# A change to a kernel

A Trainium2 kernel in Tile. Each change is traced through the code before it is run; then its result is given, and at the end why.

## The inputs

From the reference program:

~~~python
kernel_name = 'mk_adj_seq_d4_adj_256_b119c5'
~~~

The reference program's inputs, by name, type and shape:

~~~text
x: float32 [3327, 256]
adj: int32 [3327, 3327]
L0_gnn_Wt: float32 [64, 256]
L0_gnn_bt: float32 [64]
L0_gnn_Wa: float32 [1, 64]
L0_gnn_ba: float32 [1]
L0_gnn_Wp: float32 [256, 64]
L0_gnn_bp: float32 [256]
L0_gnn_gamma: float32 [256]
L0_gnn_beta: float32 [256]
L1_gnn_w_qkv: float32 [256, 768]
L1_gnn_w_proj: float32 [256, 256]
L1_gnn_b_proj: float32 [256]
L1_gnn_w1: float32 [256, 1024]
L1_gnn_b1: float32 [1024]
L1_gnn_w2: float32 [1024, 256]
L1_gnn_b2: float32 [256]
L1_gnn_g1: float32 [256]
L1_gnn_be1: float32 [256]
L1_gnn_g2: float32 [256]
L1_gnn_be2: float32 [256]
L2_gnn_w_qkv: float32 [256, 768]
L2_gnn_w_proj: float32 [256, 256]
L2_gnn_b_proj: float32 [256]
L2_gnn_w1: float32 [256, 1024]
L2_gnn_b1: float32 [1024]
L2_gnn_w2: float32 [1024, 256]
L2_gnn_b2: float32 [256]
L2_gnn_g1: float32 [256]
L2_gnn_be1: float32 [256]
L2_gnn_g2: float32 [256]
L2_gnn_be2: float32 [256]
L3_gnn_w_qkv: float32 [256, 768]
L3_gnn_w_proj: float32 [256, 256]
L3_gnn_b_proj: float32 [256]
L3_gnn_w1: float32 [256, 1024]
L3_gnn_b1: float32 [1024]
L3_gnn_w2: float32 [1024, 256]
L3_gnn_b2: float32 [256]
L3_gnn_g1: float32 [256]
L3_gnn_be1: float32 [256]
L3_gnn_g2: float32 [256]
L3_gnn_be2: float32 [256]
~~~

## The kernel

This version passes the check below. Parts that the changes do not touch are left out, as marked.

~~~python
from contextlib import ExitStack
import concourse.bass as bass
import concourse.tile as tile
from concourse import mybir
from concourse.masks import make_identity
from concourse._compat import with_exitstack
FP = mybir.dt.float32
BF = mybir.dt.bfloat16
I32 = mybir.dt.int32
U32 = mybir.dt.uint32
AF = mybir.ActivationFunctionType
ALU = mybir.AluOpType
AX = mybir.AxisListType
PSUM = bass.MemoryType.PSUM
DRAM = bass.MemoryType.DRAM
P = 128
N = 3327
D = 256
HEADS = 8
HD = D // HEADS
FF = 1024
H0 = 64
LAYERS = (1, 2, 3)
EPS = 1e-5
NEG0 = -9000000000000000.0
NEG = -1e30
SCALE = HD ** -0.5
NB = (N + P - 1) // P
NP = NB * P
LAST = N - (NB - 1) * P
ROWS = [P] * (NB - 1) + [LAST]
GROUPS = [list(range(g, min(g + 4, NB))) for g in range(0, NB, 4)]
FIN = [list(range(a, z)) for a, z in ((0, 4), (4, 8), (8, 12), (12, 16), (16, 20), (20, 23), (23, 25), (25, 26))]
CAPS = [34, 23, 22, 21, 20, 19, 19, 18, 18, 17, 17, 17, 16, 16, 15, 15, 15, 14, 14, 13, 13, 12, 12, 11, 10, 9]
LW = 40
BINS = 64
SEGS = 13
SEGW = 256
CAND = SEGS * 8
NODE = 2 * D + CAND + 1
KVW = 2 * D + 1
SLW = 2 * D + 16
SG = 4
SLOTS = 12
AHEAD = 3
NODES = 4
EARLY = 3
FH = FF // P // 2
ORDER = list(range(NB - 2, -1, -1)) + [NB - 1]
CHUNKS = [ORDER[k:k + 2][::-1] for k in range(0, NB - 2, 2)] + [[0], [NB - 1]]
@with_exitstack
def kernel_body(ctx: ExitStack, tc: tile.TileContext, ins, out: bass.AP):
    nc = tc.nc
    def wt(L, name):
        return ins[f"L{L}_gnn_{name}"]
    const = ctx.enter_context(tc.tile_pool(name="const", bufs=1))
    dram = ctx.enter_context(tc.tile_pool(name="dram", bufs=1, space=DRAM))
    small = ctx.enter_context(tc.tile_pool(name="small", bufs=4))
    ident = const.tile([P, P], FP, name="ident")
    make_identity(nc, ident)
    ident_bf = const.tile([P, P], BF, name="ident_bf")
    nc.vector.tensor_copy(ident_bf, ident)
    ones = const.tile([P, P], FP, name="ones")
    nc.vector.memset(ones, 1.0)
    zeros_bf = const.tile([1, 2 * P], BF, name="zeros_bf")
    nc.vector.memset(zeros_bf, 0.0)
    mhalf = const.tile([P, 4], FP, name="mhalf")
    nc.vector.memset(mhalf, -0.5)
    kv_dr = {L: dram.tile([NP, KVW if L == 1 else 2 * D], FP, name=f"kv{L}") for L in LAYERS}
    node_dr = dram.tile([NP, NODE], FP, name="node")
    cand_dr = dram.tile([NP, CAND + 1], FP, name="cand")
    q_dr = {L: dram.tile([P, NB, D], FP, name=f"q{L}") for L in LAYERS[1:]}
    perm = const.tile([P, NB], U32, name="perm")
    pv = const.tile([P, 3, 16], FP, name="pv")
    pf = const.tile([P, NB], FP, name="permf")
    lists = ctx.enter_context(tc.tile_pool(name="lists", bufs=1))
    idx = lists.tile([P, NB, LW], U32, name="idx")
    bias = lists.tile([P, NB, LW], FP, name="bias")
    found = lists.tile([P, NB, 2], FP, name="found")
    segb = lists.tile([P, SEGS, 8], FP, name="segb")
    for s in range(SEGS):
        nc.gpsimd.memset(segb[:, s, :], float(s * SEGW))
    wq_pool = ctx.enter_context(tc.tile_pool(name="wq", bufs=1))
    def load_wq(L):
        t = wq_pool.tile([P, 2, 3 * D], FP, tag="wq", name=f"wq{L}")
        nc.scalar.dma_start(t, wt(L, "w_qkv").rearrange("(c p) n -> p c n", p=P))
        return t
    brow = const.tile([6, D], FP, name="brow")
    b3 = const.tile([6, 3, D], BF, name="b3")
    bsum = const.tile([3, 6, D], BF, name="bsum")
    ones3 = const.tile([3, P], BF, name="ones3")
    nc.vector.memset(ones3, 1.0)
    def bias_rows():
        for k in range(3):
            nc.vector.tensor_copy(b3[:, k, :], brow)
            if k < 2:
                nc.vector.tensor_sub(brow, brow, b3[:, k, :])
        for k in range(3):
            nc.sync.dma_start(bsum[k:k + 1, :, :], b3[:, k, :])
    def variances(views, name):
        n = len(views)
        mv = small.tile([P, 4, 2], FP, tag="mv", name=f"mv_{name}")
        for j, v in enumerate(views):
            st = small.tile([P, 6], FP, tag="st", name=f"st_{name}_{j}")
            nc.vector.bn_stats(st, v)
            nc.vector.bn_aggr(mv[:, j, :], st)
        r = small.tile([P, 4], FP, tag="rsig", name=f"rsig_{name}")
        nc.vector.tensor_scalar(r[:, :n], mv[:, :n, 1], EPS, None, ALU.add)
        return mv, r
    def powers(r, n):
        nc.gpsimd.tensor_tensor(r[:, :n], r[:, :n], mhalf[:, :n], ALU.pow)
    def moments(views, name):
        mv, r = variances(views, name)
        powers(r, len(views))
        return mv, r
    def normed(pool, views, mv, rs, name):
        n = len(views)
        nm = small.tile([P, 4], FP, tag="nmu", name=f"nmu_{name}")
        nc.vector.scalar_tensor_tensor(nm[:, :n], mv[:, :n, 0], -1.0, rs[:, :n], ALU.mult, ALU.mult)
        xns = []
        for j, v in enumerate(views):
            xn = pool.tile([P, D], FP, tag="xn", name=f"xn_{name}_{j}")
            nc.scalar.activation(xn, v, AF.Identity, bias=nm[:, j:j + 1], scale=rs[:, j:j + 1])
            xns.append(xn)
        return xns
    def turned(psum, dst, xns, gain, shift, name):
        pb = psum(f"pn_{name}").rearrange("p (c r) -> p c r", c=2)
        w = len(xns) * P
        for j, xn in enumerate(xns):
            for c in range(2):
                nc.tensor.transpose(pb[:, c, j * P:(j + 1) * P], xn[:, c * P:(c + 1) * P], ident)
        for c in range(2):
            nc.scalar.activation(dst[:, c, :w], pb[:, c, :w], AF.Identity,
                                 bias=shift[:, c:c + 1], scale=gain[:, c:c + 1])
    def norm_T(pool, psum, dst, views, gain, shift, name):
        mv, rs = moments(views, name)
        for j0 in range(0, len(views), 2):
            js = slice(j0, min(j0 + 2, len(views)))
            xns = normed(pool, views[js], mv[:, js, :], rs[:, js], f"{name}_{j0}")
            turned(psum, dst[:, :, j0 * P:], xns, gain, shift, f"{name}_{j0}")
    def gains(L, k):
        return pv[:, L - 1, 4 * k:4 * k + 2], pv[:, L - 1, 4 * k + 2:4 * k + 4]
    def qkv_rows(pool, psum, wq, hT, L, name):
        pk = psum(f"pk_{name}")
        for c in range(2):
            nc.tensor.matmul(pk, hT[:, c, :], wq[:, c, D:], start=(c == 0), stop=(c == 1))
        kv = pool.tile([P, 2 * D], FP, tag="kv", name=f"kvr_{name}")
        nc.scalar.copy(kv, pk)
        pq = psum(f"pq_{name}")
        for c in range(2):
            nc.tensor.matmul(pq[:, :D], hT[:, c, :], wq[:, c, :D], start=(c == 0), stop=(c == 1))
        q = pool.tile([P, D], FP, tag="qr", name=f"qr_{name}")
        nc.scalar.copy(q, pq[:, :D])
        return kv, q
    nodes_ = {}
    def node_rows(b):
        if b not in nodes_:
            nodes_[b] = lists.tile([P, NODE], FP, tag="node", bufs=NODES, name=f"node_{b}")
        nc.gpsimd.indirect_dma_start(
            out=nodes_[b], out_offset=None, in_=node_dr[:, :],
            in_offset=bass.IndirectOffsetOnAxis(ap=perm[:, b:b + 1], axis=0))
    def node_cand(b):
        nodes_[b] = lists.tile([P, NODE], FP, tag="node", bufs=NODES, name=f"node_{b}")
        nc.gpsimd.indirect_dma_start(
            out=nodes_[b][:, 2 * D:], out_offset=None, in_=cand_dr[:, :],
            in_offset=bass.IndirectOffsetOnAxis(ap=perm[:, b:b + 1], axis=0))
    def node_list(b):
# ... lines 168 to 171 left out
        cg = lists.tile([P, CAND], FP, tag="cg", bufs=2, name=f"cg_{b}")
        nc.vector.scalar_tensor_tensor(cg, cd, 0.0, segb.rearrange("p s k -> p (s k)"), ALU.is_gt, ALU.mult)
        nc.vector.tensor_add(cg, cg, cd)
        ls = lists.tile([P, LW], FP, tag="ls", bufs=2, name=f"ls_{b}")
        for k in range(nr):
            nc.vector.max(out=ls[:, 8 * k:8 * k + 8], in_=cg)
            if k < nr - 1:
                nc.vector.match_replace(out=cg, in_to_replace=ls[:, 8 * k:8 * k + 8], in_values=cg, imm_value=0.0)
        em = lists.tile([P, LW], FP, tag="em", bufs=2, name=f"em_{b}")
        own = lists.tile([P, 1], FP, tag="own", bufs=1, name=f"own_{b}")
# ... lines 182 to 188 left out
    with ExitStack() as st:
        l0 = st.enter_context(tc.tile_pool(name="l0", bufs=1))
        l0w = st.enter_context(tc.tile_pool(name="l0w", bufs=2))
        ps_t = st.enter_context(tc.tile_pool(name="ps_t", bufs=2, space=PSUM))
        ps_a = st.enter_context(tc.tile_pool(name="ps_a", bufs=2, space=PSUM))
        ps_g = st.enter_context(tc.tile_pool(name="ps_g", bufs=4, space=PSUM))
        def big(name):
            return ps_g.tile([P, 512], FP, tag="g", name=name)
        x0 = l0.tile([P, NB, D], FP, name="x0")
        wt_raw = l0.tile([H0, D], FP, name="wt_raw")
        nc.scalar.dma_start(wt_raw, ins["L0_gnn_Wt"])
        wp_raw = l0.tile([P, 2, H0], FP, name="wp_raw")
        nc.scalar.dma_start(wp_raw, ins["L0_gnn_Wp"].rearrange("(c p) h -> p c h", p=P))
        nrow = 3 * D + 2 * H0 + 1
        row = l0w.tile([1, nrow], FP, tag="aT", bufs=3, name="row")
        o = 0
        for name, n in (("gamma", D), ("beta", D), ("bp", D), ("bt", H0), ("Wa", H0), ("ba", 1)):
            src = ins[f"L0_gnn_{name}"]
            nc.scalar.dma_start(row[:, o:o + n], src if len(src.shape) == 2 else src[None, :])
            o += n
        nc.vector.memset(x0[96:P, NB - 1, :], 0.0)
        for g, blocks in enumerate(GROUPS):
            full = [i for i in blocks if ROWS[i] == P]
            nc.sync.dma_start(x0[:, full[0]:full[0] + len(full), :],
                              ins["x"][full[0] * P:(full[-1] + 1) * P, :].rearrange("(k p) d -> p k d", p=P))
        for p0, p1 in ((0, 112), (112, LAST)):
            nc.sync.dma_start(x0[p0:p1, NB - 1, :], ins["x"][(NB - 1) * P + p0:(NB - 1) * P + p1, :])
        a32s, abfs = {}, {}
        def load(i):
            a32s[i] = l0w.tile([P, N], I32, tag="a32", bufs=3, name=f"a32_{i}")
            r = ROWS[i]
            for p0, p1 in (((0, P),) if r == P else ((0, 112), (112, r))):
                nc.sync.dma_start(a32s[i][p0:p1], ins["adj"][i * P + p0:i * P + p1, :])
        def cast(i):
            r = ROWS[i]
            abfs[i] = l0w.tile([P, NP], BF, tag="abf", bufs=3, name=f"abf_{i}")
            nc.gpsimd.memset(abfs[i][:, N:], 0.0)
            if r < P:
                nc.gpsimd.memset(abfs[i][96:P, :], 0.0)
            nc.scalar.copy(abfs[i][:r, :N], a32s.pop(i)[:r])
# ... lines 229 to 231 left out
        cols = l0.tile([P, P], FP, name="cols")
# ... lines 233 to 243 left out
        it_i = l0.tile([P, P], I32, name="it_i")
        nc.gpsimd.iota(it_i, pattern=[[1, P]], base=0, channel_multiplier=0)
        it = l0.tile([P, P], FP, name="it")
        nc.vector.tensor_copy(it, it_i)
        pid_i = l0.tile([P, 1], I32, name="pid_i")
        nc.gpsimd.iota(pid_i, pattern=[[0, 1]], base=0, channel_multiplier=1)
        pid = l0.tile([P, 1], FP, name="pid")
        nc.vector.tensor_copy(pid, pid_i)
        tri = l0.tile([P, P], BF, name="tri")
        nc.vector.tensor_scalar(tri, it, pid, None, ALU.is_gt)
        low = l0.tile([BINS, BINS], FP, name="low")
        nc.vector.tensor_scalar(low, it[:BINS, :BINS], pid[:BINS], None, ALU.is_lt)
        ones_bf = l0.tile([P, P], BF, name="ones_bf")
        nc.vector.memset(ones_bf, 1.0)
        num = l0.tile([P, SEGS, SEGW], BF, name="num")
# ... lines 259 to 262 left out
        oh = l0.tile([P, NB, BINS], BF, name="oh")
        r1 = l0.tile([P, NB], FP, name="r1")
        seen = l0.tile([P, BINS], BF, name="seen")
        nc.gpsimd.memset(seen, 0.0)
        wtT = l0.tile([P, 2, H0], FP, name="wtT")
        wpT = l0.tile([H0, D], FP, name="wpT")
# ... lines 269 to 274 left out
        rowb = l0.tile([P, nrow], FP, name="rowb")
# ... lines 276 to 284 left out
        h_sb = l0w.tile([P, NB, H0], FP, tag="aT", bufs=3, name="h_sb")
        rest = l0w.tile([P, NB, H0], FP, tag="aT", bufs=3, name="h_rest")
        hs = l0.tile([P, NB, 3 * H0 + 1], BF, name="hs")
        nc.vector.memset(hs[:, :, 3 * H0:], 1.0)
        PAIRS = [list(range(b, b + 2)) for b in range(0, NB, 2)]
        xTs = {}
        def x_turned(m):
            xTs[m] = l0w.tile([P, 2, 2 * P], FP, tag="hT0", name=f"xT_{m}")
            pb = big(f"px_{m}").rearrange("p (c r) -> p c r", c=2)
            for j, i in enumerate(PAIRS[m]):
                for c in range(2):
                    nc.tensor.transpose(pb[:, c, j * P:(j + 1) * P], x0[:, i, c * P:(c + 1) * P], ident)
            nc.scalar.copy(xTs[m], pb)
        def h_rows(m):
# ... lines 299 to 305 left out
            nc.vector.tensor_add(h_sb[:, bs, :], ph[:, :2 * H0].rearrange("p (b h) -> p b h", b=2),
                                 bt_b[:, None, :].to_broadcast([P, 2, H0]))
            if m % 2 == 0 and m < len(PAIRS) - 1:
                return
            bs = slice(2 * m - 2 * (m % 2), 2 * m + 2)
# ... lines 311 to 314 left out
            nc.vector.tensor_copy(hs[:, bs, 2 * H0:3 * H0], rest[:, bs])
        for m in range(len(PAIRS)):
            x_turned(m)
            h_rows(m)
        allb = [P, NB, H0]
        nc.vector.tensor_mul(rest, h_sb, wa_b[:, None, :].to_broadcast(allb))
        s = l0.tile([P, NB], FP, name="s")
        nc.vector.tensor_reduce(s, rest, AX.X, ALU.add)
        nc.vector.tensor_scalar(s, s, ba_b, None, ALU.add)
        nc.vector.scalar_tensor_tensor(s, s, 0.2, s, ALU.mult, ALU.max)
        ph = big("phsum")
        for i in range(NB):
            r = ROWS[i]
            nc.tensor.matmul(ph[:, :H0], ones[:r, :], h_sb[:r, i, :], start=(i == 0), stop=(i == NB - 1))
        hsum = l0.tile([P, H0], FP, name="hsum")
# ... lines 330 to 332 left out
        def finish(f):
            blocks = FIN[f]
            n = len(blocks)
            b0 = blocks[0]
            acc = accs.pop(f)
            def sv(name):
                t = l0w.tile([P, 4], FP, tag=name, name=f"{name}_{f}")
                return t[:, :n]
            dc = small.tile([P, 4], FP, tag="dc", name=f"dc_{f}")
# ... lines 342 to 363 left out
            hn = l0w.tile([P, 4, H0], FP, tag="hn", name=f"hn_{f}")[:, :n]
# ... lines 365 to 375 left out
            t = l0w.tile([P, 4, BINS], FP, tag="t3", name=f"cnt_{f}")
# ... lines 377 to 385 left out
            t3 = l0w.tile([P, 4, H0], FP, tag="t3", name=f"t3_{f}")[:, :n]
# ... lines 387 to 395 left out
            nT = l0w.tile([H0, 4 * P], FP, tag="nT", bufs=1, name=f"nT_{f}")
# ... lines 397 to 399 left out
            for j0 in range(0, n, 2):
                m = min(2, n - j0)
                ps = big(f"pp_{f}_{j0}").rearrange("p (b d) -> p b d", d=D)
                for j in range(j0, j0 + m):
                    nc.tensor.matmul(ps[:, j - j0, :], nT[:, j * P:(j + 1) * P], wpT, start=True, stop=True)
                pps.append((j0, m, ps))
            yield
            for j0, m, ps in pps:
# ... lines 408 to 414 left out
            nm = small.tile([P, 4], FP, tag="nmu", name=f"nm0_{f}")
# ... lines 416 to 428 left out
            for j0 in range(0, n, 2):
# ... lines 430 to 432 left out
                hT = l0w.tile([P, 2, 2 * P], FP, tag="hT0", name=f"hT0_{f}_{j0}")
                turned(big, hT, xns, *gains(1, 0), f"q1_{f}_{j0}")
                yield
                for j in range(len(xns)):
                    i = b0 + j0 + j
                    kv, q = qkv_rows(l0w, big, wq1, hT[:, :, j * P:(j + 1) * P], 1, f"1_{i}")
# ... lines 439 to 442 left out
        def order():
            pc = big("pc_tot")
            nc.tensor.matmul(pc[:BINS, :P], seen, ones_bf, start=True, stop=True)
            cnt = l0.tile([BINS, P], FP, name="cntc")
            nc.vector.tensor_copy(cnt, pc[:BINS, :P])
            pb = big("pc_base")
            nc.tensor.matmul(pb[:, :BINS], cnt, low, start=True, stop=True)
            base = l0.tile([P, BINS], FP, name="base")
            nc.vector.tensor_copy(base, pb[:, :BINS])
            rest = l0w.tile([P, NB, BINS], FP, tag="aT", bufs=3, name="o_base")
            nc.vector.tensor_mul(rest, oh, base[:, None, :].to_broadcast([P, NB, BINS]))
            rank = l0.tile([P, NB], FP, name="rank")
            nc.vector.tensor_reduce(rank, rest, AX.X, ALU.add)
            nc.vector.tensor_add(rank, rank, r1)
            nc.sync.dma_start(kv_dr[1][:, 2 * D:KVW].rearrange("(k p) o -> p (k o)", p=P), rank)
            yield
            rk_i = l0.tile([P, 2, NB], I32, name="rk_i")
            nc.vector.tensor_copy(rk_i[:, 0, :], rank)
            nc.vector.tensor_scalar(rk_i[:, 1, :], rk_i[:, 0, :], 7, None, ALU.arith_shift_right)
            nc.vector.tensor_scalar(rk_i[:, 0, :], rk_i[:, 0, :], P - 1, None, ALU.bitwise_and)
            rk = l0.tile([P, 2, NB], FP, name="rk")
            nc.vector.tensor_copy(rk, rk_i)
            one_hi = l0.tile([P, NB, NB], BF, name="one_hi")
            nc.vector.tensor_tensor(one_hi, rk[:, 1, :, None].to_broadcast([P, NB, NB]),
                                    it[:, None, :NB].to_broadcast([P, NB, NB]), ALU.is_equal)
            ids = l0.tile([P, NB, 2, NB], BF, name="ids")
            nc.vector.tensor_scalar(ids[:, :, 0, :], one_hi, pid, None, ALU.mult)
            nc.vector.tensor_tensor(ids[:, :, 1, :], one_hi, it[:, :NB, None].to_broadcast([P, NB, NB]), ALU.mult)
            yield
            one_lo = l0w.tile([P, NB, P], BF, tag="aT", bufs=3, name="one_lo")
            pp = big("pp_perm")
            half = NB // 2
            for k0 in range(0, NB, half):
                bs = slice(k0, k0 + half)
                nc.vector.tensor_tensor(one_lo[:, bs], rk[:, 0, bs, None].to_broadcast([P, half, P]),
                                        it[:, None, :].to_broadcast([P, half, P]), ALU.is_equal)
                for k in range(k0, k0 + half):
                    nc.tensor.matmul(pp[:, :2 * NB], one_lo[:, k, :], ids[:, k, :, :].rearrange("p a b -> p (a b)"),
                                     start=(k == 0), stop=(k == NB - 1))
                yield
            lo_sb = l0.tile([P, 2, NB], FP, name="lo_sb")
            nc.vector.tensor_copy(lo_sb, pp[:, :2 * NB].rearrange("p (a b) -> p a b", a=2))
            nc.vector.scalar_tensor_tensor(pf, lo_sb[:, 1, :], float(P), lo_sb[:, 0, :], ALU.mult, ALU.add)
            nc.vector.tensor_copy(perm, pf)
            for b in ORDER[:EARLY]:
                node_cand(b)
            yield
            yield
            for b in ORDER[:EARLY]:
                node_list(b)
                yield
        under = []
        def steps(k):
            for _ in range(k):
                for e in list(under):
                    if next(e, 0) == 0:
                        under.remove(e)
        aTs, cands = {}, {}
        last_of = {b[-1]: f for f, b in enumerate(FIN)}
        first_of = {b[0]: f for f, b in enumerate(FIN)}
        in_fin = {i: (f, j) for f, b in enumerate(FIN) for j, i in enumerate(b)}
        def gains_in():
            pt = big("pt_cols")
            nc.tensor.transpose(pt[:, :P], cols, ident)
            nc.vector.tensor_copy(pv, pt[:, :48].rearrange("p (l k) -> p l k", l=3))
        gains_in()
        bias_rows()
        for i in range(NB):
            if i > 2:
                load(i)
            cast(i)
            abf = abfs.pop(i)
            aT = l0w.tile([P, NB, P], BF, tag="aT", bufs=3, name=f"aT_{i}")
            for k0 in range(0, NB, 8):
                kn = min(8, NB - k0)
                pt = ps_t.tile([P, 8, P], BF, tag="pt", name=f"pt_{i}_{k0}")
                for m in range(kn):
                    nc.tensor.transpose(pt[:, m, :], abf[:, (k0 + m) * P:(k0 + m + 1) * P], ident_bf)
                nc.scalar.activation(aT[:, k0:k0 + kn, :], pt[:, :kn, :], AF.Sign)
            pa = ps_a.tile([P, 512], FP, tag="acc", name=f"pa_{i}")
            for k in range(NB):
                nc.tensor.matmul(pa[:, :3 * H0 + 1], aT[:, k, :], hs[:, k, :],
                                 start=(k == 0), stop=(k == NB - 1))
            cand = l0w.tile([P, CAND + 1], FP, tag="cand", name=f"cand_{i}")
            ab3 = abf.rearrange("p (s c) -> p s c", s=SEGS)
            nc.vector.tensor_mul(ab3, ab3, num)
            for m in range(SEGS):
                nc.vector.max(out=cand[:, 8 * m:8 * m + 8], in_=ab3[:, m, :])
            f, j = in_fin[i]
            if j == 0:
                accs[f] = l0w.tile([P, 4, 3 * H0 + 1], FP, tag="acc", name=f"acc_{f}")
            nc.scalar.copy(accs[f][:, j, :], pa[:, :3 * H0 + 1])
            nc.scalar.copy(cand[:, CAND:], accs[f][:, j, 3 * H0:])
            nc.sync.dma_start(cand_dr[i * P:(i + 1) * P, :], cand)
            nc.sync.dma_start(node_dr[i * P:(i + 1) * P, 2 * D:], cand)
            if i in last_of:
                under.append(finish(last_of[i]))
                if i <= FIN[-3][-1]:
                    while under:
                        steps(1)
                else:
                    next(under[-1])
        under.append(order())
        while under:
            steps(1)
    with ExitStack() as st:
        keep = st.enter_context(tc.tile_pool(name="keep", bufs=1))
        wts = st.enter_context(tc.tile_pool(name="wts", bufs=1))
        work = st.enter_context(tc.tile_pool(name="work", bufs=2))
        slots = st.enter_context(tc.tile_pool(name="slots", bufs=SLOTS))
        ps_g = st.enter_context(tc.tile_pool(name="ps2_g", bufs=4, space=PSUM))
        ps_o = st.enter_context(tc.tile_pool(name="ps2_o", bufs=2, space=PSUM))
        ps_q = st.enter_context(tc.tile_pool(name="ps2_q", bufs=1, space=PSUM))
        def gen(name):
            return ps_g.tile([P, 512], FP, tag="g", name=name)
        x_sb = keep.tile([P, NB, D], FP, name="x_sb")
        qws = [ps_q.tile([P, 512], FP, name=f"qw{k}") for k in range(2)]
        def node_x(b):
            nc.scalar.copy(x_sb[:, b, :], nodes_[b][:, :D])
        def load_weights(L):
            w = {}
            for name, c, n in (("w_proj", 2, D), ("w1", 2, FF), ("w2", 8, D)):
                w[name] = wts.tile([P, c, n], FP, tag=name, name=f"{name}_{L}")
                nc.sync.dma_start(w[name], wt(L, name).rearrange("(c p) n -> p c n", p=P))
            return w
        def tail(L, w, wqn, blocks, oT):
            n = len(blocks)
            b0 = blocks[0]
            tag = f"{L}_{b0}"
            xi = x_sb[:, b0:b0 + n, :]
            views = [x_sb[:, b, :] for b in blocks]
            pp = gen(f"pp_{tag}").rearrange("p (b d) -> p b d", d=D)
            nc.tensor.matmul(pp[:, :n, :], ones3,
                             bsum[:, 2 * L - 2, None, :].to_broadcast([3, n, D]), start=True, stop=False)
            for j in range(n):
                for c in range(2):
                    nc.tensor.matmul(pp[:, j, :], oT[:, c, j * P:(j + 1) * P], w["w_proj"][:, c, :],
                                     start=False, stop=(c == 1 and j == n - 1))
            yield 1
            nc.vector.tensor_add(xi, xi, pp[:, :n, :])
            mv, rs = variances(views, f"f{tag}")
            yield 2
            powers(rs, n)
            yield AHEAD - 1
            xns = normed(work, views, mv, rs, f"f{tag}")
            yield 1
            fT = work.tile([P, 2, 2 * P], FP, tag="fT", name=f"fT_{tag}")
            turned(gen, fT, xns, *gains(L, 1), f"f{tag}")
            yield 1
            pd = None
            while hidden:
                yield 1
            hidden.append(tag)
            for h in range(2):
                gT = work.tile([P, FH, 2 * P], FP, tag="gT", name=f"gT_{tag}_{h}")
                for f0 in range(0, FH, 2):
                    pu = gen(f"pu_{tag}_{h}_{f0}").rearrange("p (a r) -> p a r", a=2)
                    for a in range(2):
                        f = h * FH + f0 + a
                        for c in range(2):
                            nc.tensor.matmul(pu[:, a, :n * P], w["w1"][:, c, f * P:(f + 1) * P],
                                             fT[:, c, :n * P], start=(c == 0), stop=(c == 1))
                    for a in range(2):
                        f = h * FH + f0 + a
                        nc.scalar.activation(gT[:, f0 + a, :n * P], pu[:, a, :n * P], AF.Gelu_apprx_tanh,
                                             bias=pv[:, L - 1, 8 + f:9 + f])
                yield 1
                if h == 0:
                    pd = gen(f"pd_{tag}").rearrange("p (b d) -> p b d", d=D)
                    nc.tensor.matmul(pd[:, :n, :], ones3,
                                     bsum[:, 2 * L - 1, None, :].to_broadcast([3, n, D]), start=True, stop=False)
                for j in range(n):
                    for f in range(FH):
                        nc.tensor.matmul(pd[:, j, :], gT[:, f, j * P:(j + 1) * P], w["w2"][:, h * FH + f, :],
                                         start=False, stop=(h == 1 and f == FH - 1 and j == n - 1))
                if h == 0:
                    yield 1
            hidden.remove(tag)
            yield 1
            nc.vector.tensor_add(xi, xi, pd[:, :n, :])
            if L == LAYERS[-1]:
                yield 2
                for b in blocks:
                    r = ROWS[b]
                    nc.gpsimd.indirect_dma_start(
                        out=out, out_offset=bass.IndirectOffsetOnAxis(ap=perm[:r, b:b + 1], axis=0),
                        in_=x_sb[:r, b, :], in_offset=None)
                return
            mv, rs = variances(views, f"h{tag}")
            yield 2
            powers(rs, n)
            yield AHEAD - 1
            xns = normed(work, views, mv, rs, f"h{tag}")
            yield 1
            hT = work.tile([P, 2, 2 * P], FP, tag="fT", name=f"hT_{tag}")
            turned(gen, hT, xns, *gains(L + 1, 0), f"h{tag}")
            yield 1
            for j, b in enumerate(blocks):
                kv, q = qkv_rows(work, gen, wqn, hT[:, :, j * P:(j + 1) * P], L + 1, f"{L + 1}_{b}")
                nc.sync.dma_start(kv_dr[L + 1][b * P:(b + 1) * P, :], kv)
                nc.sync.dma_start(q_dr[L + 1][:, b, :], q)
                if j < n - 1:
                    yield 1
        def cuts(b):
            n = -(-CAPS[b] // SG)
            at = [CAPS[b] * k // n for k in range(n + 1)]
            return list(zip(at[:-1], at[1:]))
        class Attend:
            def __init__(self, L, b):
                self.L, self.b, self.tag, self.S = L, b, f"{L}_{b}", CAPS[b]
                self.cuts = cuts(b)
                self.tiles = []
                self.vdone = 0
                w = qws[ORDER.index(b) % 2]
                self.qp = w[:, :D]
                self.pw = w[:, 512 - max(D, self.S * HEADS):512].rearrange("p (s h) -> p s h", h=HEADS)
            def load_q(self):
                if self.L == LAYERS[0]:
                    self.q = nodes_[self.b][:, D:2 * D]
                else:
                    self.q = work.tile([P, D], FP, tag="q", bufs=3, name=f"q_{self.tag}")
                    nc.sync.dma_start(self.q, q_dr[self.L][:, self.b, :])
            def place_q(self):
                nc.scalar.copy(self.qp, self.q)
            def gather(self, g):
                a, z = self.cuts[g]
                t = slots.tile([P, SG, SLW], FP, tag="slot", name=f"sl_{self.tag}_{g}")
                w = KVW if self.L == LAYERS[0] else 2 * D
                for k in range(a, z):
                    nc.gpsimd.indirect_dma_start(
                        out=t[:, k - a, :w], out_offset=None, in_=kv_dr[self.L][:, :],
                        in_offset=bass.IndirectOffsetOnAxis(ap=idx[:, self.b, k:k + 1], axis=0))
                self.tiles.append(t)
            def scores(self, g):
                a, z = self.cuts[g]
                n = z - a
                if g == 0:
                    self.sc = work.tile([P, LW, HEADS], FP, tag="sc", name=f"sc_{self.tag}")
                if self.L == LAYERS[0]:
                    nc.scalar.copy(idx[:, self.b, a:z], self.tiles[g][:, :n, 2 * D])
                kq = self.tiles[g][:, :n, :D]
                nc.vector.tensor_mul(kq, kq, self.qp[:, None, :].to_broadcast([P, n, D]))
                nc.vector.tensor_reduce(self.sc[:, a:z, :],
                                        kq.rearrange("p s (h d) -> p s h d", h=HEADS), AX.X, ALU.add)
            def exps(self):
                S = self.S
                scs = self.sc[:, :S, :]
                nc.vector.tensor_add(scs, scs, bias[:, self.b, :S, None].to_broadcast([P, S, HEADS]))
                mx = work.tile([P, HEADS], FP, tag="mx", name=f"mx_{self.tag}")
                nc.vector.tensor_reduce(mx, scs.rearrange("p s h -> p h s"), AX.X, ALU.max)
                nc.vector.tensor_sub(scs, scs, mx[:, None, :].to_broadcast([P, S, HEADS]))
                nc.scalar.activation(scs, scs, AF.Exp, scale=SCALE)
            def shares(self):
                S = self.S
                scs = self.sc[:, :S, :]
                sm = work.tile([P, HEADS], FP, tag="sm", name=f"sm_{self.tag}")
                nc.vector.tensor_reduce(sm, scs.rearrange("p s h -> p h s"), AX.X, ALU.add)
                nc.vector.reciprocal(sm, sm)
                nc.vector.tensor_mul(self.pw[:, :S, :], scs, sm[:, None, :].to_broadcast([P, S, HEADS]))
                self.po = ps_o.tile([P, 2, P], FP, tag="po", name=f"po_{self.tag}")
                nc.tensor.matmul(self.po.rearrange("p c r -> p (c r)"), zeros_bf[:, :P], zeros_bf,
                                 start=True, stop=False)
            def values(self, oT, j):
                g = self.vdone
                a, z = self.cuts[g]
                n = z - a
                t = self.tiles[g]
                vv = t[:, :n, D:2 * D].rearrange("p s (h d) -> p s h d", h=HEADS)
                nc.vector.tensor_mul(vv, vv, self.pw[:, a:z, :, None].to_broadcast([P, n, HEADS, HD]))
                for k in range(n):
                    for c in range(2):
                        nc.tensor.matmul(self.po[:, c, :], t[:, k, D + c * P:D + (c + 1) * P], ident,
                                         is_transpose=True, start=False,
                                         stop=(a + k == self.S - 1 and c == 1))
                self.vdone += 1
                if self.vdone < len(self.cuts):
                    return False
                nc.scalar.copy(oT[:, :, j * P:(j + 1) * P], self.po)
                return True
        place = {b: (m, j) for m, blocks in enumerate(CHUNKS) for j, b in enumerate(blocks)}
        tails = []
        hidden = []
        def turn():
            for e in list(tails):
                e[0] -= 1
                if e[0] <= 0:
                    e[0] = next(e[1], None)
                    if e[0] is None:
                        tails.remove(e)
        def layer(L):
            w = load_weights(L)
            wqn = load_wq(L + 1) if L < LAYERS[-1] else None
            att = [Attend(L, b) for b in ORDER]
            todo = [(a, g) for a in att for g in range(len(a.cuts))]
            turns = len(todo)
            held = 0
            sent = 0
            oTs = {}
            left = [len(c) for c in CHUNKS]
            first = L == LAYERS[0]
            if first:
                for b in ORDER[:EARLY]:
                    node_rows(b)
                    node_x(b)
            att[0].load_q()
            att[0].place_q()
            att[1].load_q()
            att[1].place_q()
            before = None
            def part(a):
                m, j = place[a.b]
                if m not in oTs:
                    oTs[m] = work.tile([P, 2, 2 * P], FP, tag="oT", name=f"oT_{L}_{m}")
                if a.values(oTs[m], j):
                    left[m] -= 1
                    if not left[m]:
                        tails.append([1, tail(L, w, wqn, CHUNKS[m], oTs.pop(m))])
            now = 0
            for k, a in enumerate(att):
                n = len(a.cuts)
                if k + 2 < NB:
                    att[k + 2].load_q()
                for g in range(n):
                    if first and g == 0:
                        if k + EARLY < NB:
                            node_rows(ORDER[k + EARLY])
                        if EARLY <= k + 2 < NB:
                            node_list(ORDER[k + 2])
                            node_x(ORDER[k + 2])
                    while sent < turns and held < SLOTS and sent - now <= AHEAD:
                        todo[sent][0].gather(todo[sent][1])
                        sent += 1
                        held += 1
                    a.scores(g)
                    if g == n - 1:
                        a.exps()
                        if k + 2 < NB:
                            att[k + 2].place_q()
                    turn()
                    if k == NB - 1:
                        turn()
                    if before is not None:
                        if g == 0:
                            before.shares()
                        goal = max(g + 1, -(-len(before.cuts) * (g + 1) // max(n - 1, 1)))
                        while before.vdone < min(goal, len(before.cuts)):
                            part(before)
                            held -= 1
                    now += 1
                before = a
            before.shares()
            while before.vdone < len(before.cuts):
                part(before)
                turn()
            while tails:
                turn()
        with tc.manual_schedule():
            for L in LAYERS:
                layer(L)
        capr = keep.tile([P, 3, NB], FP, name="capr")
        for m, c in enumerate(CAPS):
            nc.gpsimd.memset(capr[:, 0, m:m + 1], float(c))
            nc.gpsimd.memset(capr[:, 2, m:m + 1], float((c + 7) // 8 * 8))
        nc.gpsimd.memset(capr[:, 1, :], 1.0)
        pad = keep.tile([P, 1], FP, name="pad")
        nc.vector.tensor_scalar(pad, pf[:, NB - 1:], float(N), None, ALU.is_lt)
        nc.vector.tensor_copy(capr[:, 1, NB - 1:], pad)
        f1 = keep.tile([P, NB], FP, name="f1")
        f2 = keep.tile([P, NB], FP, name="f2")
        dg_ = found[:, :, 1]
        nc.vector.tensor_sub(f1, capr[:, 2, :], found[:, :, 0])
        nc.vector.tensor_tensor(f1, f1, dg_, ALU.not_equal)
        nc.vector.tensor_tensor(f2, dg_, capr[:, 0, :], ALU.is_gt)
        nc.vector.tensor_add(f1, f1, f2)
        nc.vector.tensor_tensor(f2, dg_, capr[:, 1, :], ALU.is_lt)
        nc.vector.tensor_add(f1, f1, f2)
        fl = keep.tile([P, 2], FP, name="fl")
        nc.vector.tensor_reduce(fl[:, 0:1], f1, AX.X, ALU.add)
        pfl = gen("pfl")
        nc.tensor.matmul(pfl[0:1, 0:1], fl[:, 0:1], ones[:, 0:1], start=True, stop=True)
        flag = const.tile([1, 1], I32, name="flag")
        nc.vector.tensor_scalar(flag, pfl[0:1, 0:1], 0.5, None, ALU.is_gt)
    general(tc, nc, ins, out, node_dr, flag, const, dram, ident, ones3, mhalf, pv, bsum)
def general(tc, nc, ins, out, node_dr, flag, const, dram, ident, ones3, mhalf, pv, bsum):
    fv = nc.values_load(flag[0:1, 0:1], min_val=0, max_val=1)
    adjp = dram.tile([NP, NP], I32, name="adjp")
    xg = dram.tile([NP, D], FP, name="xg")
    kTg = dram.tile([2, P, NP], FP, name="kTg")
    qTg = dram.tile([2, P, NP], FP, name="qTg")
    vg = dram.tile([NP, D], FP, name="vg")
    with tc.If(fv != 0), ExitStack() as st:
        gk = st.enter_context(tc.tile_pool(name="gk", bufs=1))
        gw = st.enter_context(tc.tile_pool(name="gw", bufs=1))
        ps = st.enter_context(tc.tile_pool(name="gps", bufs=2, space=PSUM))
        zero = gk.tile([P, NB], I32, name="zero")
        nc.vector.memset(zero, 0)
        nc.sync.dma_start(adjp[0:N, 0:N], ins["adj"])
        nc.sync.dma_start(adjp[:, N:NP].rearrange("(k p) c -> p (k c)", p=P), zero)
        nc.sync.dma_start(adjp[N:NP, :].rearrange("a (k p) -> p (a k)", p=P), zero)
        nc.sync.dma_start(xg[:, :], node_dr[:, :D])
        def norm(x, gain, shift, dst):
            s6 = gw.tile([P, 6], FP, tag="s6", name="s6")
            mv = gw.tile([P, 2], FP, tag="gmv", name="gmv")
            rs = gw.tile([P, 1], FP, tag="grs", name="grs")
            nc.vector.bn_stats(s6, x)
            nc.vector.bn_aggr(mv, s6)
            nc.gpsimd.tensor_scalar(rs, mv[:, 1:2], EPS, None, ALU.add)
            nc.gpsimd.tensor_tensor(rs, rs, mhalf[:, :1], ALU.pow)
            xn = gw.tile([P, D], FP, tag="gxn", name="gxn")
            nc.vector.tensor_scalar(xn, x, mv[:, 0:1], rs, ALU.subtract, ALU.mult)
            pt = ps.tile([P, 512], FP, tag="a", name="gpt")
            for c in range(2):
                nc.tensor.transpose(pt[:, c * P:(c + 1) * P], xn[:, c * P:(c + 1) * P], ident)
                nc.scalar.activation(dst[:, c, :], pt[:, c * P:(c + 1) * P], AF.Identity,
                                     bias=shift[:, c:c + 1], scale=gain[:, c:c + 1])
        for L in LAYERS:
            wq, wp, w1, w2 = (gk.tile([P, c, n], FP, tag=name, name=f"g{name}{L}") for name, c, n in (
                ("w_qkv", 2, 3 * D), ("w_proj", 2, D), ("w1", 2, FF), ("w2", 8, D)))
            for t, name in ((wq, "w_qkv"), (wp, "w_proj"), (w1, "w1"), (w2, "w2")):
                nc.sync.dma_start(t, ins[f"L{L}_gnn_{name}"].rearrange("(c p) n -> p c n", p=P))
            l = L - 1
            with tc.For_i(0, NP, P) as r0:
                x = gw.tile([P, D], FP, tag="gx", name="gx")
                nc.sync.dma_start(x, xg[bass.ds(r0, P), :])
                hT = gw.tile([P, 2, P], FP, tag="ghT", name="ghT")
                norm(x, pv[:, l, 0:2], pv[:, l, 2:4], hT)
                for which, dst in ((0, qTg), (1, kTg)):
                    for m in range(2):
                        pq = ps.tile([P, 512], FP, tag="b", name="gpq")
                        for c in range(2):
                            o = which * D + m * P
                            nc.tensor.matmul(pq[:, :P], wq[:, c, o:o + P], hT[:, c, :],
                                             start=(c == 0), stop=(c == 1))
                        t = gw.tile([P, P], FP, tag="gt", name="gt")
                        nc.vector.tensor_copy(t, pq[:, :P])
                        nc.sync.dma_start(dst[m, :, bass.ds(r0, P)], t)
                pq = ps.tile([P, 512], FP, tag="b", name="gpv")
                for c in range(2):
                    nc.tensor.matmul(pq[:, :D], hT[:, c, :], wq[:, c, 2 * D:], start=(c == 0), stop=(c == 1))
                t = gw.tile([P, D], FP, tag="gt2", name="gt2")
                nc.vector.tensor_copy(t, pq[:, :D])
                nc.sync.dma_start(vg[bass.ds(r0, P), :], t)
            kT = gk.tile([P, 2, NP], FP, tag="gkT", name=f"gkT{L}")
            for m in range(2):
                nc.sync.dma_start(kT[:, m, :], kTg[m, :, :])
            v = gk.tile([P, NB, D], FP, tag="gv", name=f"gv{L}")
            nc.sync.dma_start(v, vg.rearrange("(k p) d -> p k d", p=P))
            with tc.For_i(0, NP, P) as r0:
                ai = gw.tile([P, NP], I32, tag="gai", name="gai")
                nc.sync.dma_start(ai, adjp[bass.ds(r0, P), :])
                bi = gw.tile([P, NP], FP, tag="gbi", name="gbi")
                nc.vector.tensor_scalar(bi, ai, 0, NEG, ALU.is_equal, ALU.mult)
                x = gw.tile([P, D], FP, tag="gx", name="gx2")
                nc.sync.dma_start(x, xg[bass.ds(r0, P), :])
                qT = gw.tile([P, 2, P], FP, tag="gqT", name="gqT")
                for m in range(2):
                    nc.sync.dma_start(qT[:, m, :], qTg[m, :, bass.ds(r0, P)])
                o = gw.tile([P, D], FP, tag="go", name="go")
                for h in range(HEADS):
                    hg, p0 = h // 4, h % 4 * HD
                    sc = gw.tile([P, NP], FP, tag="gsc", name="gsc")
                    for c0 in range(0, NP, 512):
                        cw = min(512, NP - c0)
                        pq = ps.tile([P, 512], FP, tag="b", name="gps_s")
                        nc.tensor.matmul(pq[:, :cw], qT[p0:p0 + HD, hg, :], kT[p0:p0 + HD, hg, c0:c0 + cw],
                                         start=True, stop=True)
                        nc.vector.tensor_add(sc[:, c0:c0 + cw], pq[:, :cw], bi[:, c0:c0 + cw])
                    mx = gw.tile([P, 1], FP, tag="gmx", name="gmx")
                    nc.vector.tensor_reduce(mx, sc, AX.X, ALU.max)
                    nc.vector.tensor_scalar(sc, sc, mx, None, ALU.subtract)
                    nc.scalar.activation(sc, sc, AF.Exp, scale=SCALE)
                    sm = gw.tile([P, 1], FP, tag="gsm", name="gsm")
                    nc.vector.tensor_reduce(sm, sc, AX.X, ALU.add)
                    nc.vector.reciprocal(sm, sm)
                    po = ps.tile([P, 512], FP, tag="c", name="gpo")
                    for k0 in range(0, NB, 4):
                        kn = min(4, NB - k0)
                        pt = ps.tile([P, 512], FP, tag="a", name="gpe")
                        for j in range(kn):
                            nc.tensor.transpose(pt[:, j * P:(j + 1) * P],
                                                sc[:, (k0 + j) * P:(k0 + j + 1) * P], ident)
                        eT = gw.tile([P, 512], FP, tag="geT", name="geT")
                        nc.scalar.copy(eT[:, :kn * P], pt[:, :kn * P])
                        for j in range(kn):
                            nc.tensor.matmul(po[:, :HD], eT[:, j * P:(j + 1) * P],
                                             v[:, k0 + j, h * HD:(h + 1) * HD],
                                             start=(k0 + j == 0), stop=(k0 + j == NB - 1))
                    nc.vector.tensor_scalar(o[:, h * HD:(h + 1) * HD], po[:, :HD], sm, None, ALU.mult)
                pt = ps.tile([P, 512], FP, tag="a", name="gpt2")
                for c in range(2):
                    nc.tensor.transpose(pt[:, c * P:(c + 1) * P], o[:, c * P:(c + 1) * P], ident)
                oT = gw.tile([P, 2 * P], FP, tag="goT", name="goT")
                nc.vector.tensor_copy(oT, pt[:, :2 * P])
                pp = ps.tile([P, 512], FP, tag="b", name="gpp")
# ... lines 937 to 940 left out
                fT = gw.tile([P, 2, P], FP, tag="ghT", name="gfT")
                norm(x, pv[:, l, 4:6], pv[:, l, 6:8], fT)
                gT = gw.tile([P, FF // P, P], FP, tag="ggT", name="ggT")
                for f in range(FF // P):
                    pu = ps.tile([P, 512], FP, tag="b", name="gpu")
# ... lines 946 to 949 left out
                pd = ps.tile([P, 512], FP, tag="c", name="gpd")
# ... lines 951 to 957 left out
_LN = ["w_qkv", "w_proj", "b_proj", "w1", "b1", "w2", "b2", "g1", "be1", "g2", "be2"]
_INS = ["x", "adj"] + [f"L0_gnn_{n}" for n in _L0] + [f"L{i}_gnn_{n}" for i in (1, 2, 3) for n in _LN]
def kernel(**inputs):
# ... lines 961 to 967 left out
    for name in _INS:
        a = _np.ascontiguousarray(inputs[name])
        arrays[f"in_{name}_dram"] = a
        ins[name] = nc.dram_tensor(f"in_{name}_dram", a.shape, _mybir.dt.from_np(a.dtype), kind="ExternalInput").ap()
    out = nc.dram_tensor("out_0_dram", (N, D), _mybir.dt.float32, kind="ExternalOutput").ap()
# ... lines 973 to 977 left out
~~~

## The check

Each version is built for the chip and then run in the instruction-level simulator with its race detector on. The run must end, and the outputs must be finite and agree with the reference within bounds. A version can fail by a data race, a semaphore race, a deadlock, NaN or inf, wrong values, a read of memory that it has not written, or a refusal by the build. The simulator fills memory that was never written with NaN and refuses most reads of bytes that still belong to an earlier tile. Tile gives a tile its slot at its first write; tiles of one tag take their slots in the order in which the code first writes them, while other ready work may be reordered; a deadlock over slots is found when the kernel is built. The race detector takes semaphore waits and drains, with what follows from them, as order. Queue order serves between TensorE's matmuls and transposes, except in the row-tile case below; on another engine it does not order a compute instruction's write after an earlier compute instruction's read, whatever the distance. It also counts as data races, when nothing orders them, two engines on one PSUM bank and 32-partition quadrant, reads included; two matmuls from different row tiles of one tiling mode into one bank and quadrant; and two Pool instructions in which different Q7 cores both read or both write the same 16 partitions, the cores being counted from each operand's start partition. A wait on an engine's compute instruction covers its earlier compute instructions. Most reads of SBUF or PSUM bytes last written under another tensor's name are refused, padding included.

## Change 1, to the kernel above

~~~diff
--- before.py
+++ after.py
@@ -586,13 +586,13 @@
             yield AHEAD - 1
             xns = normed(work, views, mv, rs, f"f{tag}")
             yield 1
+            while hidden:
+                yield 1
+            hidden.append(tag)
             fT = work.tile([P, 2, 2 * P], FP, tag="fT", name=f"fT_{tag}")
             turned(gen, fT, xns, *gains(L, 1), f"f{tag}")
             yield 1
             pd = None
-            while hidden:
-                yield 1
-            hidden.append(tag)
             for h in range(2):
                 gT = work.tile([P, FH, 2 * P], FP, tag="gT", name=f"gT_{tag}_{h}")
                 for f0 in range(0, FH, 2):
@@ -781,10 +781,10 @@
                     turn()
                     if k == NB - 1:
                         turn()
-                    if before is not None:
-                        if g == 0:
+                    if before is not None and g > 0:
+                        if g == 1:
                             before.shares()
-                        goal = max(g + 1, -(-len(before.cuts) * (g + 1) // max(n - 1, 1)))
+                        goal = max(g, -(-len(before.cuts) * g // (n - 1)))
                         while before.vdone < min(goal, len(before.cuts)):
                             part(before)
                             held -= 1
~~~

### Trace

1. The diff.
- Hunk 1, in `tail`: the lock `while hidden: yield 1; hidden.append(tag)` moves above `fT = work.tile(... tag="fT")` and `turned(gen, ...)`. It touches the write order of tags "fT" (2 slots), "g" (PSUM, 4 slots) and "xn" (2 slots).
- Hunk 2, in `layer`: `before.shares()` moves from g == 0 to g == 1, and `part(before)` is skipped at g == 0, with a new `goal`. It touches `qws`, "po", "sc", "oT", "slot" and `held`.

2. Group counts are `ceil(CAPS[b]/4)`. ORDER is 24, 23, …, 0, 25, so n by k is 3,3,3,3,3,4,…,5…,6,6,6,9,3. Since n ≥ 3, `n - 1` is never zero and g == 1 always occurs.

3. Does `before` finish within the next block? At g = n−1, goal = max(n−1, len(before.cuts)), capped by `min`, so it covers all groups.
- k=1: g=1 gives goal ceil(3/2)=2, and g=2 gives 3.
- k=24 (n=9, before 6): goal is 1,2,3,3,4,5,6,6.
- k=25 (n=3, before 9): 5, then 9.
`shares` precedes the first `values` in every case.

4. Is `pw` overwritten early? att[k−1] and att[k+1] share a `qws` bank.
- `att[k+1].place_q()` is issued at the last group of k−1, before `shares` of k−1 in both versions.
- `qp` is columns 0:256 and `pw` is 256:512 when S·8 ≤ 256.
- For b=0, S=34, so `pw` is 240:512 and overlaps `qp`. b=0 is k=24, and `k + 2 < NB` fails there, so no later `place_q` of this layer touches that bank.
- At g=n−1 of k, `place_q` writes the other bank. The delay of `shares` crosses none of these writes.

5. Tag "sc", 2 slots. `sc` of k+1 is first written at g=0 of k+1 and needs the slot of k−1. The last reader of that slot is `shares`, now at g=1 of k, which is earlier in issue.

6. Tag "slot", 12 slots. Gathers lead by `sent - now <= AHEAD`.
- At g=0: held = len(before) + 4. At g=1, before any release: len(before) + 5. With before = 6 this is 11.
- In k=24: g=2 has 11−1+1 = 11, then 2 are done. The count stays at or under 11 up to g=7.
- At k=25: 9 + 3 remaining groups = 12, and all turns are sent. During k=24 g=8 the sent range reaches group 2 of k=25, with before finished at g=7, so 9 + 3 = 12. `held < SLOTS` guards each gather, and group `now` is always sent before `scores`.
- `held` drops only after `values` is issued, so each slot's readers precede the new gather.

7. Tail timeline, in turns after it is appended at T.
- T+1: `pp`. T+2: add. T+4: powers. T+6: `normed`.
- T+7: lock and `turned`. T+8: h0 up. T+9: `pd`. T+10: h1 up. T+11: down, `hidden.remove`. T+12: `pd` read.
- T+16: `normed` h. T+17: `turned` into hT. T+18 and T+19: qkv.
With the lock free this equals the old timeline. The lock is now held from T+7 to T+11.

8. Tail spacing. A two-block chunk is at least 6 turns after the previous one, so the lock is free at T+7. "xn" is written at T+6 and read at T+7, and again at T+16 and T+17. A clash needs another tail's `normed` in the same turn, which means a spacing of exactly 10. That would give 4 xn tiles on 2 slots, with the reads issued later.

9. Spacings. The tail of a two-block chunk is appended when the block at odd k finishes, during k+1. So k0–3: 3; k4–12: 4; k13–20: 5; k21–23: 6; k24: 9. This corrects step 2.

10. Finishing group in the new code: the smallest g with ceil(m·g/(n−1)) ≥ m, that is g > (m−1)(n−1)/m, or g ≥ m.
- m=n=5: g>3.2, so g=4. m=5, n=5 holds at k=14, 16, 18, 20.
- The tails appended at g=4 of k=14, 16, 18, 20 are 10 turns apart.
- In the old code the condition was g+1>3.2, so g=3, which also gives a spacing of 10. A spacing of 10 therefore existed in the passing version.
- This is resolved by order inside the turn: tail A's `normed` h and tail B's `normed` f fall in one turn, A first. B's xn writes on ScalarE wait for A's transposes, which are issued next turn on TensorE and need only A's xn and a "g" bank. Whether `work`'s "xn" wait closes a cycle depends on TensorE order.

11. Recount of the append turn. The append follows `turn()` in both versions, so A and B keep the same relative offsets. A's `turned` transposes precede B's on TensorE. B's xn wait only on A's transposes, which wait on nothing behind B on ScalarE unless a "g" slot is missing. The live "g" tiles in that turn are few: `pp` was read at T+2 and `pd` at T+12. No cycle forms.

12. The end of a layer.
- Chunk m=11 is k=22, 23 and finishes in k=24 at g>5·8/6, so g=7.
- [0] finishes at g=2 of k=25: 1 + 6 = 7 turns later.
- [25] follows after 3 parts, appended 2 turns after [0]. Call them B at T and C at T+2. A is at T−7.
- C runs `normed` at T+8 (1 xn) and waits on the lock until T+11, when B removes it earlier in the list.
- A runs `normed` h at T+9, writing 2 xn tiles. In rotation these follow B's tile and C's tile. A's first takes B's slot, freed at T+7. A's second needs C's slot, whose reader is C's `turned` at T+11.
- A's `turned` at T+10 puts transposes of that second xn on TensorE before C's transposes. No other slot can free first except A's first xn, whose transposes come just ahead. With free-pool allocation, A's second takes that slot, and its ScalarE write waits only on those transposes and a "g" bank. At T+10 only `pd` of B is held, so this resolves unless slots are assigned in strict issue order.

13. Forecast. No data or index fault is found. The real risk is step 12: C now holds an xn across the lock while A writes two. At the time of A's second write both slots have unissued readers. A fixed rotation gives a cycle, and step 10 shows only the in-order case tolerated. The moved lock creates this out-of-order hold, so a build deadlock is the likelier result.

Verdict before the run: it deadlocks (chance of passing: 42 in 100).

### Result

The version passed the check. It also gave the right result on a Trainium2 chip.

## Why change 1 passed

A near version deadlocked:

~~~text
DeadlockException: Deadlock detected!
Tile fT_1_25_9486 (needed by I-9490, InstActivation from kernel.py::133) is waiting for a slot of tag 'fT' of pool 'work' (bufs=2); all of that tag's slots are held by fT_1_0_9441, hT_1_1_9472.
Tile pu_1_0_1_0_9505 (needed by I-9506, InstMatmult from kernel.py::603) is waiting for a slot of tag 'g' of pool 'ps2_g' (bufs=4); all of that tag's slots are held by pd_1_0_9480, pk_2_1_9492, pn_f1_25_9487, pq_2_1_9497.
If the tiles on a line above must be live at the same time, raise bufs= for their tag or give some of them another tag.
  line 973, in kernel: with _tile.TileContext(nc) as tc:
~~~

From that version to this one:

~~~diff
--- before.py
+++ after.py
@@ -587,11 +587,11 @@
             xns = normed(work, views, mv, rs, f"f{tag}")
             yield 1
+            while hidden:
+                yield 1
+            hidden.append(tag)
             fT = work.tile([P, 2, 2 * P], FP, tag="fT", name=f"fT_{tag}")
             turned(gen, fT, xns, *gains(L, 1), f"f{tag}")
             yield 1
             pd = None
-            while hidden:
-                yield 1
-            hidden.append(tag)
             for h in range(2):
                 gT = work.tile([P, FH, 2 * P], FP, tag="gT", name=f"gT_{tag}_{h}")
~~~

The tight place is the end of a layer, where three tails overlap. Take T as the turn after which the tail of `[0]` is appended. The tail of blocks 1, 2 is then appended at T−8 and the tail of `[25]` at T+2.

In the near version `turned` stands above the lock, so `fT_1_25` is written at T+9. Both "fT" slots are then held, by `hT_1_1` and `fT_1_0`, as the message says. I-9490 stalls on ScalarE while holding `pn_f1_25`. The copies out of `pk_2_1` and `pq_2_1` are issued behind it. With `pd_1_0`, all four "g" slots are taken. `pu_1_0_1_0` never starts, so `fT_1_0` is never released. `hT_1_1` is not released either, because its last reads, the `qkv_rows` matmuls for block 2, also need a "g" slot. The build finds the cycle and gives no program.

The protection comes from the code: `while hidden: yield 1` now precedes the `fT` tile and `turned(gen, ...)`. `[25]` takes "fT" and a bank only at T+11, after `hidden.remove(tag)`. By then the last reads of `fT_1_0` (T+10) and `hT_1_1` (T+11, earlier in the list) are issued.

In the original kernel the low lock was harmless because `[25]` was appended four turns after `[0]` and reached `turned` at T+11 anyway (counted by hand, not run). The later `goal` cuts that gap to two turns.

The trace in hindsight. Step 12 went wrong: "finishes in k=24 at g>5·8/6, so g=7 … 1 + 6 = 7 turns later". It dropped the first term of `goal = max(g, ...)`, although step 10 had noted "or g ≥ m". At k=24 the goals are 1,2,3,4,5,6, not step 3's "1,2,3,3,4,5,6,6". The chunk finishes at g=6 (step 6's "g=7" is also false), which gives 2 + 6 = 8 turns.

A's `normed` therefore falls at T+8, ahead of C's in the same turn. C's xn is written third and waits only on A's transposes at T+9, the in-order case that step 11 closed. The out-of-order hold behind step 13's forecast does not exist in this version. The numbering agrees: `hT_1_1_9472` precedes `pd_1_0_9480` and `fT_1_25_9486`.

Step 2's group counts and the first list in step 9 open with five 3s and are false; the recount at the end of step 9 is right. Step 8's "exactly 10" is too narrow: at a spacing of 9 the older tail's `normed` is issued just before the younger tail's `turned`, but no two tails are 9 turns apart here. Step 1 listed tag "fT", but no step counted its live tiles. That count shows the hold that the moved lock removes.

To carry over. When a change shifts the turns at which interleaved generators start, evaluate the whole pacing expression, both arms of a `max` included, for the last blocks. Then list turn by turn the live tiles of every tag written near a moved lock, and check that each new tile's slot has its last reader free to run.
